# A change to a kernel

A Trainium2 kernel in raw Bass. Each change is traced through the code before it is run; then its result is given, and at the end why.

## The inputs

From the reference program:

~~~python
kernel_name = 'mk_gnn_resnorm_d2_gnn_r64_ab9b79'
~~~

The reference program's inputs, by name, type and shape:

~~~text
x: float32 [100000, 64]
src: int32 [50000]
dst: int32 [50000]
edge_attr_64: float32 [50000, 64]
edge_weight: float32 [50000]
edge_weight_n2: float32 [50000]
L0_gnn_W1: float32 [128, 128]
L0_gnn_b1: float32 [128]
L0_gnn_W2: float32 [128, 64]
L0_gnn_b2: float32 [64]
L1_gnn_Wq: float32 [4, 16, 16]
L1_gnn_Wk: float32 [4, 16, 16]
L1_gnn_Wv: float32 [4, 16, 16]
~~~

## The kernel

This version passes the check below. Parts that the changes do not touch are left out, as marked.

~~~python
from contextlib import ExitStack
import concourse.bass as bass
from concourse import mybir
F32 = mybir.dt.float32
BF16 = mybir.dt.bfloat16
I32 = mybir.dt.int32
ALU = mybir.AluOpType
ACT = mybir.ActivationFunctionType
AX_X = mybir.AxisListType.X
P = 128
G = 4
J = 8
JL = 2 * J
HELD = 32
LAG = 6
# ... lines 16 to 21 stand in the diff
    HID = W1.shape[1]
    HEADS, FH, _ = Wq.shape
    SB = E // P // G
    T = SB * G
    TF = E // P - T
    TL = T + TF
    TAIL = E - P * TL
    assert 0 < TF < G and 0 < TAIL < P
    COLS = SB * J
    REST = (N - P * COLS) // J
    assert REST * J == N - P * COLS and 0 < REST <= P
# ... lines 33 to 48 stand in the diff
    def at(i, off):
        return 4 * i + off, off % 2
    def at_last(i, off):
        return 8 * i + off, off % 8
    def exists(k, last=SB):
        return not isinstance(k, int) or 0 <= k <= last
# ... lines 55 to 58 left out
    def rows(k):
        return REST if is_tail(k) else P
    def cols(of, k):
        return of[:, T:TL + 1] if is_tail(k) else of[:, bass.ds(k * G, G)]
    def nodes_of(a, k):
        w = a.shape[1]
        if is_tail(k):
            return a[P * COLS:N, :].rearrange("(p j) w -> p (j w)", p=REST)
# ... lines 67 to 74 stand in the diff
        return P, JL
    def last_nodes(a, f):
        if isinstance(f, int) and f >= CH:
            return nodes_of(a, SB - 1 + f - CH)
        return a[0:P * COLS, :].rearrange("(p j) f -> p (j f)", p=P)[:, bass.ds(f * JL * F, JL * F)]
    def reuse(eng, semaphore, count):
        if not isinstance(count, int) or count > 0:
            eng.wait_ge(semaphore, count)
    def v3(tile, inner=F):
        return tile.rearrange("p (c f) -> p c f", f=inner)
    with ExitStack() as ctx:
        def sb(name, shape, dt=F32):
            return ctx.enter_context(nc.sbuf_tensor(name, shape, dt))
        def sem(name):
            return ctx.enter_context(nc.semaphore(name))
        def slots_of(make, name, *args, slots=2):
            return [make(f"{name}{n}", *args) for n in range(slots)]
        def for_chains(make, name, *args, slots=2):
# ... lines 93 to 99 stand in the diff
        w2 = sb("w2", [HID, F])
        w2c = sb("w2c", [HID, F])
# ... lines 102 to 108 stand in the diff
        wqT = sb("wqT", [F, F])
        wkT = sb("wkT", [F, F])
        wzv = sb("wzv", [F, 2 * F])
# ... lines 112 to 143 stand in the diff
        hT = slots_of(sb, "hT", [HID, 4 * P], slots=3)
        dev = {"e_": sb("dev_e", [P, G * F]), "n_": sb("dev_n", [P, JF])}
        sq = {"e_": sb("sq_e", [P, G * F]), "n_": sb("sq_n", [P, JF])}
        sqsum = {"e_": sb("sqsum_e", [P, G]), "n_": sb("sqsum_n", [P, J])}
        std = {"e_": sb("std_e", [P, G]), "n_": sb("std_n", [P, J])}
        rstd = {"e_": sb("rstd_e", [P, G]), "n_": sb("rstd_n", [P, J])}
# ... lines 150 to 164 left out
        b1_ps, zw_ps = banks[6][:, 0:1], banks[7][0:F, 64:64 + F]
        wqT_ps, wkT_ps = banks[7][0:F, 128:128 + F], banks[7][0:F, 192:192 + F]
        t_ps = banks[0:2]
        h_ps = banks[2:4]
        y_ps = banks[4:6]
# ... lines 170 to 179 stand in the diff
            "f_add f_sq f_sqsum f_std f_rstd f_out").split()}
        attr_in = slots_of(sem, "attr_in")
        x_loaded = slots_of(sem, "x_loaded")
        x_stored = slots_of(sem, "x_stored")
        same_stored = slots_of(sem, "same_stored", slots=4)
        same_in = slots_of(sem, "same_in", slots=4)
        got = slots_of(sem, "got", slots=4)
        node_in = slots_of(sem, "node_in", slots=4)
        x1_stored = slots_of(sem, "x1_stored", slots=4)
        f_in = slots_of(sem, "f_in", slots=8)
        f_stored = slots_of(sem, "f_stored", slots=8)
        chain = [{n: sem(f"{n}_{c}") for n in
                  ("col", "row", "same", "moved", "node", "target", "sum", "pay", "scatter", "landed")}
                 for c in ("s1", "d1", "s2")]
        block = ctx.enter_context(nc.Block())
        def all_sums_landed(eng):
# ... lines 196 to 202 stand in the diff
            return min(k, SB + 1) + 2 * min(max(k - BEHIND, 0), SB + 1)
        def quad_of(k, q):
            return quads_before(k) + q - (isinstance(k, int) and k > SB)
        def in_step(k, q):
            return exists(k) if q == 0 else exists(k - BEHIND)
        def quad(i, off, q):
# ... lines 209 to 215 left out
            return u, slot, k - BEHIND, rows(k - BEHIND), G
        def turned_before(k, q):
            if q == 1 and in_step(k, 0):
                return quad_of(k, 1)
# ... lines 220 to 236 stand in the diff
                        "(p t) -> p t", p=n)).then_inc(S["idx_loaded"], 16)
            attr_main = edge_attr[0:P * T, :].rearrange("(p t) f -> p (t f)", p=P)
            def load_attr(i, off):
                k, s = at(i, off)
                if not exists(k):
                    return
                reuse(sp, S["attr_split"], k - 1)
                if is_tail(k):
                    sp.dma_start(attr[s][:, 0:TF * F], edge_attr[P * T:P * TL, :].rearrange(
                        "(p t) f -> p (t f)", p=P)).then_inc(attr_in[s], 16)
# ... lines 247 to 264 stand in the diff
                    return
                sp.wait_ge(chain[0]["same"], k + 1)
                w = tiles(k) * (tiles(k) + 1) // 2 * P
                sp.dma_start(same_kept[bass.ds(k * P, P), 0:w], same[0][off % 4][:, 0:w]).then_inc(
# ... lines 269 to 294 stand in the diff
                sp.wait_ge(same_stored[s], 16 * ((SB - s) // 4 + 1))
            def nodes_step(i, off, stores=True):
                k = at(i, off - AHEAD)[0]
                if exists(k):
                    if not isinstance(k, int) or k >= 4:
                        sp.wait_ge(S["res"], quads_before(k + BEHIND - 3))
                    sp.dma_start(nin[(off - AHEAD) % 4][0:rows(k), :], nodes_of(table, k)).then_inc(
                        node_in[(off - AHEAD) % 4], 16)
                k = at(i, off)[0]
                if exists(k):
                    reuse(sp, chain[2]["sum"], k - 3)
                    w = tiles(k) * (tiles(k) + 1) // 2 * P
                    sp.dma_start(same[0][off % 4][:, 0:w], same_kept[bass.ds(k * P, P), 0:w]).then_inc(
                        same_in[off % 4], 16)
                k = at(i, off - BEHIND - 4)[0]
                if exists(k) and stores and not (isinstance(k, int) and k < HELD):
                    sp.wait_ge(S["n_x1"], k + 1)
                    sp.dma_start(nodes_of(x1, k), x1n[off % 4][0:rows(k), :]).then_inc(x1_stored[off % 4], 16)
# ... lines 313 to 322 left out
            sp.wait_ge(chain[2]["scatter"], 16 * (TL + 1))
            sp.wait_ge(S["n_x1"], SB + 1)
            for s in range(4):
                sp.wait_ge(x1_stored[s], 16 * ((SB - s) // 4 + 1 - HELD // 4))
            def load_last(i, off, kept=False):
# ... lines 328 to 330 left out
                sp.dma_start(rows_l[s][0:n, 0:c * F], last_nodes(acc, f)).then_inc(f_in[s], 16)
                if not kept:
                    reuse(sp, S["f_add"], f - 3)
                    sp.dma_start(x1_in[off % 4][0:n, 0:c * F], last_nodes(x1, f)).then_inc(f_in[s], 16)
# ... lines 335 to 344 left out
            for s in range(8):
                sp.wait_ge(f_stored[s], 16 * ((CH + 1 - s) // 8 + 1))
        @block.gpsimd
        def _(pool):
            nc.gpsimd.memset(ident[:, :], 0.0).then_inc(S["filled"], 1)
            nc.gpsimd.memset(earlier[:, :], 1.0).then_inc(S["filled"], 1)
            pool.wait_ge(S["filled"], 2)
            nc.gpsimd.affine_select(out=ident[:, :], in_=ident[:, :], compare_op=ALU.not_equal, fill=1.0, base=0,
                                    pattern=[[-1, P]], channel_multiplier=1).then_inc(S["ident_made"], 1)
            own = earlier[:, (G - 1) * P:G * P]
            nc.gpsimd.affine_select(out=own, in_=own, compare_op=ALU.is_ge, fill=0.0, base=0,
                                    pattern=[[-1, P]], channel_multiplier=1).then_inc(S["mask_made"], 1)
            nc.gpsimd.iota(spare_i[:, :], pattern=[[P, G]], base=N, channel_multiplier=1).then_inc(S["spare_made"], 1)
            def scatter(ch, dest, c, i, off):
                k, s = at(i, off)
                sm = chain[ch]
                pool.wait_ge(sm["pay"], k + 1)
                if not isinstance(k, int) or k > 0:
                    pool.wait_ge(sm["scatter"], 16 * G * k)
                    pool.sem_inc(sm["landed"], 1)
                for g in range(tiles(k)):
# ... lines 366 to 384 stand in the diff
                for g in range(tiles(k)):
                    n = TAIL if is_tail(k) and g == TF else P
                    nc.gpsimd.indirect_dma_start(
                        xg[off % 4][0:n, g * ROW:(g + 1) * ROW], None, table[:, :],
                        bass.IndirectOffsetOnAxis(ap=gidx[off % 4][0:n, g:g + 1], axis=0)).then_inc(got[off % 4], 16)
            def edges_step(i, off):
                k = at(i, off)[0]
                if exists(k):
                    pool.wait_ge(S["gidx"], k + 1)
                    if not isinstance(k, int) or k >= 4:
                        pool.wait_ge(S["res"], quads_before(k - 4) + 1)
# ... lines 396 to 406 left out
            def scale_last(i, off):
# ... lines 408 to 413 left out
                nc.gpsimd.tensor_tensor(t, t, rstd_l[off % 4][0:n, 0:c].unsqueeze(2).to_broadcast([n, c, F]),
                                        ALU.mult).then_inc(S["f_out"], 1)
            for n in range(8):
                scale_last(0, n - 3)
            with pool.Fori(1, CH // 8) as i:
                for n in range(8):
                    scale_last(i, n - 3)
            for f in range(CH, CH + 5):
# ... lines 422 to 432 stand in the diff
                own = slice(h * FH, (h + 1) * FH)
                act.dma_start(wq[own, own], Wq[h]).then_inc(S["w_loaded"], 16)
                act.dma_start(wk[own, own], Wk[h]).then_inc(S["w_loaded"], 16)
                act.dma_start(wzv[own, F + h * FH:F + (h + 1) * FH], Wv[h]).then_inc(S["w_loaded"], 16)
            def stage_col(c, i, off):
                k, s = at(i, off)
                reuse(act, chain[c]["node"], k - 3)
                nc.scalar.copy(col[c][off % 4][:, 0:tiles(k)], cols(idx_f[c], k)).then_inc(chain[c]["col"], 1)
            def copy_pay(c, i, off):
                k, s = at(i, off)
                act.wait_ge(chain[c]["sum"], k + 1)
                act.wait_ge(chain[c]["target"], k + 1)
# ... lines 445 to 476 stand in the diff
                    return
                reuse(act, got[off % 4], 16 * G * (i + off // 4))
                nc.scalar.copy(gidx[off % 4][:, 0:tiles(k)], cols(idx_f[1], k)).then_inc(S["gidx"], 1)
            def copy_turned(i, off, q):
# ... lines 481 to 483 left out
                act.wait_ge(S["turned"], u + 1)
                reuse(act, S["hid"], u - 1)
                nc.scalar.copy(xaT[v][:, 0:count * n], t_ps[q // 2][:, 0:count * n]).then_inc(S["turn_sb"], 1)
            def relu(i, off, q):
# ... lines 488 to 490 left out
                act.wait_ge(S["hid"], u + 1)
                reuse(act, S["y"], u - 2)
                nc.scalar.activation(hT[q][:, 0:count * n], h_ps[v][:, 0:count * n], ACT.Relu,
                                     bias=b1x[:, 0:1]).then_inc(S["hid_sb"], 1)
            def size(pre, k):
                return (P, tiles(k)) if pre == "e_" else (rows(k), J)
            def square(pre, i, off):
# ... lines 498 to 501 left out
                act.wait_ge(S["res"], quads_before(k) + 1 if pre == "e_" else quads_before(k + BEHIND + 1))
                reuse(act, S[pre + "sqsum"], k)
                nc.scalar.activation(sq[pre][0:n, 0:c * F], dev[pre][0:n, 0:c * F], ACT.Square).then_inc(S[pre + "sq"], 1)
            def root(pre, i, off):
# ... lines 506 to 509 left out
                act.wait_ge(S[pre + "sqsum"], k + 1)
                reuse(act, S[pre + "rstd"], k)
                nc.scalar.activation(std[pre][0:n, 0:c], sqsum[pre][0:n, 0:c], ACT.Sqrt, scale=1.0 / F,
                                     bias=eps[0:n, 0:1]).then_inc(S[pre + "std"], 1)
# ... lines 514 to 526 left out
                nc.scalar.copy(target[0][off % 4][:, 0:tiles(k)], cols(node_kept, k)).then_inc(chain[2]["target"], 1)
# ... lines 528 to 565 left out
            def root_last(i, off):
# ... lines 567 to 572 left out
                nc.scalar.activation(std_l[off % 4][0:n, 0:c], sqsum_l[off % 4][0:n, 0:c], ACT.Sqrt, scale=1.0 / F,
                                     bias=eps[0:n, 0:1]).then_inc(S["f_std"], 1)
# ... lines 575 to 587 left out
            with act.Fori(1, CH // 8) as i:
                for n in range(8):
                    last_step(i, n)
            for f in range(CH, CH + 6):
# ... lines 592 to 599 stand in the diff
            nc.tensor.transpose(wkT_ps, wk[:, :], ident[0:F, 0:F]).then_inc(S["fold_ps"], 1)
            pe.wait_ge(S["w_turned"], 2)
            nc.tensor.matmul(zw_ps, wqT[:, :], wkT[:, :], start=True, stop=True).then_inc(S["fold_ps"], 1)
            def turn_cols(c, i, off):
                k, s = at(i, off)
                pe.wait_ge(chain[c]["col"], k + 1)
                reuse(pe, chain[c]["same"], k - 1)
                for g in range(tiles(k)):
                    last = nc.tensor.transpose(row_ps[c][s][:, g * P:(g + 1) * P],
                                               col[c][off % 4][:, g:g + 1].to_broadcast([P, P]), ident[:, :])
                last.then_inc(chain[c]["row"], 1)
            def sum_same(sums_at, same_of, k, s):
                for a in range(tiles(k)):
                    for b in range(a, tiles(k)):
                        at_b = (b * (b + 1) // 2 + a) * P
                        for part in range(3):
                            last = nc.tensor.matmul(sums_at[:, a * F:(a + 1) * F], same_of[:, at_b:at_b + P],
# ... lines 617 to 620 left out
            def sums_step(i, off):
                for c in (0, 1):
                    if exists(at(i, off)[0]):
                        turn_cols(c, i, off)
                k, s = at(i, off - 1)
                if exists(k):
                    pe.wait_ge(S["attr_split"], k + 1)
                    for c in (0, 1):
                        pe.wait_ge(chain[c]["same"], k + 1)
                        reuse(pe, chain[c]["pay"], k - 1)
                        slot = (off - 1) % 4 if c == 0 else s
                        sum_same(sum_ps[c][s], same[c][slot], k, s).then_inc(chain[c]["sum"], 1)
# ... lines 633 to 639 left out
            def turn(i, off, q):
# ... lines 641 to 655 left out
                for c in range(count):
                    last = nc.tensor.transpose(t_ps[q // 2][:, c * n:(c + 1) * n],
# ... lines 658 to 667 left out
            def project(i, off, q):
# ... lines 669 to 673 left out
                for c in range(count):
                    last = nc.tensor.matmul(y_ps[v][0:n, c * F:(c + 1) * F], hT[q][:, c * n:(c + 1) * n], w2c[:, :],
                                            start=True, stop=True)
                last.then_inc(S["y"], 1)
            def turn_x1(i, off):
# ... lines 679 to 681 left out
                for g in range(tiles(k)):
                    last = nc.tensor.transpose(t_ps[1][0:F, g * P:(g + 1) * P], x1e[s][:, g * F:(g + 1) * F], ident[:, :])
                last.then_inc(S["x_turned"], 1)
            def project_edges(i, off):
# ... lines 686 to 690 left out
                for g in range(tiles(k)):
                    last = nc.tensor.matmul(zv_ps[:, g * 2 * F:(g + 1) * 2 * F], xeT[s][:, g * P:(g + 1) * P], wzv[:, :],
# ... lines 693 to 719 left out
            pe.wait_ge(S["weights_made"], 3)
# ... lines 721 to 728 left out
        def _(dve):
            nc.vector.memset(zeros[:, :], 0.0).then_inc(S["zero_made"], 1)
            for w in (wq, wk, wzv):
                nc.vector.memset(w[:, :], 0.0).then_inc(S["w_zero"], 1)
            nc.vector.memset(eps[:, :], EPS).then_inc(S["eps_made"], 1)
            nc.vector.memset(weight[:, TL:TL + 1], 0.0)
            dve.wait_ge(S["spare_made"], 1)
            nc.vector.tensor_copy(spare_f[:, :], spare_i[:, :]).then_inc(S["table_step"], 1)
            dve.wait_ge(S["table_step"], 1)
            dve.wait_ge(S["idx_loaded"], 16 * 12)
            for c in (0, 1):
                nc.vector.tensor_copy(idx_f[c][:, 0:TL], idx_i[c][:, 0:TL])
                nc.vector.tensor_copy(idx_f[c][:, TL:TL + 1], spare_f[:, TF:TF + 1]).then_inc(S["table_step"], 1)
            dve.wait_ge(S["table_step"], 3)
            for c in (0, 1):
                nc.vector.tensor_copy(idx_f[c][0:TAIL, TL:TL + 1],
                                      idx_i[c][0:TAIL, TL:TL + 1]).then_inc(S["table_step"], 1)
            for n, lo, hi in ((P, 0, TL), (TAIL, TL, TL + 1)):
                nc.vector.scalar_tensor_tensor(out=weight[0:n, lo:hi], in0=ew[0:n, lo:hi], scalar=float(FH) ** -0.5,
                                               in1=ew2[0:n, lo:hi], op0=ALU.mult, op1=ALU.mult)
            dve.wait_ge(S["table_step"], 5)
            for c in (0, 1):
                nc.vector.tensor_tensor(to_spare[c][:, 0:T].rearrange("p (k g) -> p k g", g=G),
                                        spare_f[:, :].unsqueeze(1).to_broadcast([P, SB, G]),
                                        idx_f[c][:, 0:T].rearrange("p (k g) -> p k g", g=G), ALU.subtract)
# ... lines 754 to 764 stand in the diff
            nc.vector.tensor_copy(wkT[:, :], wkT_ps).then_inc(S["w_turned"], 1)
# ... lines 766 to 773 stand in the diff
                dve.wait_ge(sm["row"], k + 1)
                if c == 0:
                    reuse(dve, same_stored[slot], 16 * (i + off // 4))
                reuse(dve, sm["sum"], k - (3 if c == 0 else 1))
                for b in range(t):
                    w, at_b = (b + 1) * P, b * (b + 1) // 2 * P
                    last = nc.vector.scalar_tensor_tensor(
                        out=same[c][slot][:, at_b:at_b + w], in0=row_ps[c][s][:, 0:w],
                        scalar=col[c][off % 4][:, b:b + 1], in1=earlier[:, G * P - w:G * P],
                        op0=ALU.is_equal, op1=ALU.mult, accum_out=rank[c][s][:, b:b + 1])
                last.then_inc(sm["same"], 1)
                dve.wait_ge(sm["same"], k + 1)
                nc.vector.scalar_tensor_tensor(out=move[c][s][:, 0:t], in0=rank[c][s][:, 0:t], scalar=1.5,
                                               in1=cols(to_spare[c], k), op0=ALU.is_gt,
                                               op1=ALU.mult).then_inc(sm["moved"], 1)
                dve.wait_ge(sm["moved"], k + 1)
                where = cols(node_kept, k) if c == 0 else node[:, 0:t]
                nc.vector.tensor_tensor(where, move[c][s][:, 0:t], col[c][off % 4][:, 0:t],
# ... lines 792 to 799 stand in the diff
                value, rest = value[:, 0:t, :], rest[:, 0:t, :]
                high, mid, low = (v3(parts[s][:, part, 0:t * F]) for part in range(3))
                nc.vector.tensor_copy(high, value).then_inc(S[name + "_high"], 1)
                dve.wait_ge(S[name + "_high"], k + 1)
                nc.vector.tensor_tensor(rest, value, high, ALU.subtract).then_inc(S[name + "_left"], 1)
                dve.wait_ge(S[name + "_left"], k + 1)
# ... lines 806 to 839 stand in the diff
                    return
                if pre == "e_":
                    dve.wait_ge(got[off % 4], 16 * G * (i + off // 4) + 16 * tiles(k))
                    v = v3(xg[off % 4][:, 0:tiles(k) * ROW], ROW)
# ... lines 844 to 850 stand in the diff
                    return
                u, v, k, n, c = quad(i, off, q)
                if q == 0:
                    tile, place = xg[off % 4], dev["e_"][:, :]
                else:
                    tile = nin[off % 4][:, (q - 1) * G * ROW:q * G * ROW]
                    place = dev["n_"][:, (q - 1) * G * F:q * G * F]
# ... lines 858 to 864 stand in the diff
                k = at(i, off)[0]
                if not exists(k):
                    return
                n, c = size(pre, k)
                dve.wait_ge(S[pre + "sq"], k + 1)
                reuse(dve, S[pre + "std"], k)
                nc.vector.tensor_reduce(sqsum[pre][0:n, 0:c], v3(sq[pre][0:n, 0:c * F]), AX_X,
                                        ALU.add).then_inc(S[pre + "sqsum"], 1)
            def normalize(pre, i, off, kept=False):
# ... lines 874 to 877 left out
                dve.wait_ge(S[pre + "std"], k + 1)
                nc.vector.reciprocal(rstd[pre][0:n, 0:c], std[pre][0:n, 0:c]).then_inc(S[pre + "rstd"], 1)
                dve.wait_ge(S[pre + "rstd"], k + 1)
                if pre == "e_":
                    reuse(dve, S["x_turned"], k - 1)
                    place = x1e[s][:, 0:c * F]
                elif kept or (isinstance(k, int) and k < HELD):
                    place = held[:, bass.ds(k * JF, JF)]
                else:
                    reuse(dve, x1_stored[off % 4], 16 * (i + off // 4 - HELD // 4))
                    place = x1n[off % 4][0:n, :]
                nc.vector.tensor_tensor(v3(place), v3(dev[pre][0:n, 0:c * F]),
                                        rstd[pre][0:n, 0:c].unsqueeze(2).to_broadcast([n, c, F]),
                                        ALU.mult).then_inc(S[pre + "x1"], 1)
# ... lines 892 to 1003 left out
def kernel(**inputs):
# ... lines 1005 to 1010 left out
    for name in _INS:
        a = _np.ascontiguousarray(inputs[name])
        arrays[f"in_{name}"] = a
        args.append(nc.dram_tensor(f"in_{name}", a.shape, _mybir.dt.from_np(a.dtype), kind="ExternalInput").ap())
# ... lines 1015 to 1018 left out
~~~

## The check

Each version is built for the chip and then run in the instruction-level simulator with its race detector on. The run must end, and the outputs must be finite and agree with the reference within bounds. A version can fail by a data race, a semaphore race, a deadlock, NaN or inf, wrong values, a read of memory that it has not written, or a refusal by the build. The simulator fills memory that was never written with NaN and refuses most reads of bytes that still belong to an earlier tile. The race detector takes semaphore waits and drains, with what follows from them, as order. Queue order serves between TensorE's matmuls and transposes, except in the row-tile case below; on another engine it does not order a compute instruction's write after an earlier compute instruction's read, whatever the distance. It also counts as data races, when nothing orders them, two engines on one PSUM bank and 32-partition quadrant, reads included; two matmuls from different row tiles of one tiling mode into one bank and quadrant; and two Pool instructions in which different Q7 cores both read or both write the same 16 partitions, the cores being counted from each operand's start partition. A wait on an engine's compute instruction covers its earlier compute instructions. Most reads of SBUF or PSUM bytes last written under another tensor's name are refused, padding included.

## Change 1, to the kernel above

~~~diff
--- before.py
+++ after.py
@@ -16,6 +16,9 @@
 BEHIND = 4
 AHEAD = 2
 EPS = 1e-5
+SHARED = 4
+EARLY = 32
+FROM = 48
 def build(nc, x, src, dst, edge_attr, edge_w, edge_w2, W1, b1, W2, b2, Wq, Wk, Wv, out):
     N, F = x.shape
     E = edge_attr.shape[0]
@@ -33,16 +36,19 @@
     SPARE = G * P
     JF, CH = J * F, SB // 2
     assert SB % 4 == 1 and BEHIND == 4 and HELD % 16 == 0
-    ROW = 4 * F
+    ROW = 5 * F
     RP = 792
     NT = P * RP
     assert NT >= N + SPARE and (NT - N) % 32 == 0 and RP % 4 == 0
-    ZW = 9 * F
+    ZW = 18 * F
+    ZEROED = EARLY - 2 * SHARED
     PIECES = SB // 4 - 2
-    assert RP * F % (4 * ZW) == 0 and RP * F // (4 * ZW) == PIECES
+    assert RP * F % (4 * ZW) == 0 and RP * F // (2 * ZW) == PIECES and RP % ZEROED == 0
+    assert 2 * (SB - FROM) == SB + 1 and SHARED == 4 and EARLY % 4 == 0 and FROM % 4 == 0
     BLOCKS = G * (G + 1) // 2
     table = nc.dram_tensor("table", (NT, ROW), F32).ap()
     sums = table.rearrange("n (s f) -> (n s) f", f=F)
+    early = [nc.dram_tensor(f"early_{c}", (NT, F), F32).ap() for c in "sd"]
     acc = nc.dram_tensor("acc", (NT, F), F32).ap()
     x1 = nc.dram_tensor("x1", (N, F), F32).ap()
     same_kept = nc.dram_tensor("same_kept", ((SB + 1) * P, BLOCKS * P), BF16).ap()
@@ -67,8 +73,8 @@
         return a[0:P * COLS, :].rearrange("(p j) w -> p (j w)", p=P)[:, bass.ds(k * J * w, J * w)]
     def x_place(k):
         if is_tail(k):
-            return table[P * COLS:N, :].rearrange("(p j) w -> p j w", p=REST)[:, :, 2 * F:4 * F]
-        return table[0:P * COLS, :].rearrange("(p j) w -> p j w", p=P)[:, bass.ds(k * J, J), 2 * F:4 * F]
+            return table[P * COLS:N, :].rearrange("(p j) w -> p j w", p=REST)[:, :, 0:3 * F]
+        return table[0:P * COLS, :].rearrange("(p j) w -> p j w", p=P)[:, bass.ds(k * J, J), 0:3 * F]
     def last_size(f):
         if isinstance(f, int) and f >= CH:
             return (P, J) if f == CH else (REST, J)
@@ -93,7 +99,6 @@
             return [slots_of(make, f"{name}{c}_", *args, slots=slots) for c in "sd"]
         def views(tile, n, w):
             return [tile[:, k * w:(k + 1) * w] for k in range(n)]
-        zeros = sb("zeros", [P, ZW])
         ident = sb("ident", [P, P])
         earlier = sb("earlier", [P, G * P])
         w1 = sb("w1", [2 * F, HID])
@@ -102,7 +107,7 @@
         total_w = sb("total_w", [HID, 1])
         b1c = sb("b1c", [HID, 1])
         b1x = sb("b1x", [HID, 1])
-        b2c = sb("b2c", [2 * F, 1])
+        b2c = sb("b2c", [F, 1])
         b2r = sb("b2r", [P, F])
         wq = sb("wq", [F, F])
         wk = sb("wk", [F, F])
@@ -112,32 +117,36 @@
         eps = sb("eps", [P, 1])
         idx_i = [sb("src_i", [P, TL + 1], I32), sb("dst_i", [P, TL + 1], I32)]
         idx_f = [sb("src_f", [P, TL + 1]), sb("dst_f", [P, TL + 1])]
-        to_spare = [sb("src_spare", [P, TL + 1]), sb("dst_spare", [P, TL + 1])]
         node_kept = sb("node_kept", [P, TL + 1])
         spare_i = sb("spare_i", [P, G], I32)
         spare_f = sb("spare_f", [P, G])
         ew = sb("ew", [P, TL + 1])
         ew2 = sb("ew2", [P, TL + 1])
         weight = sb("weight", [P, TL + 1])
-        attr = slots_of(sb, "attr", [P, G * F])
         col = for_chains(sb, "col", [P, G], slots=4)
         same = [slots_of(sb, "sames", [P, BLOCKS * P], BF16, slots=4),
                 slots_of(sb, "samed", [P, BLOCKS * P], BF16)]
         parts = slots_of(sb, "parts", [P, 3, G * F], BF16)
-        left = sb("left", [P, G * F])
         rank = for_chains(sb, "rank", [P, G])
         move = for_chains(sb, "move", [P, G])
         node = sb("node", [P, G])
         target = for_chains(sb, "target", [P, G], I32, slots=4)
-        pay = for_chains(sb, "pay", [P, G * F], slots=4)
         gidx = slots_of(sb, "gidx", [P, G], I32, slots=4)
-        edge_rows = sb("edge_rows", [P, 4 * JL * F])
+        edge_rows = sb("edge_rows", [P, 4 * G * ROW])
         node_rows = sb("node_rows", [P, 4 * J * ROW])
         node_out = sb("node_out", [P, 4 * JL * F])
         held = sb("held", [P, HELD * JF])
+        zeros = held[:, 0:ZW]
+        to_spare = [held[:, ZW + c * (TL + 1):ZW + (c + 1) * (TL + 1)] for c in (0, 1)]
+        quads = views(held[:, HELD * JF - 7 * G * F:], 7, G * F)
+        attr, left = quads[0:2], quads[2]
+        pay = [slots_of(sb, "pay", [P, G * F], slots=4), quads[3:7]]
+        assert ZW + 2 * (TL + 1) <= HELD * JF - 7 * G * F
         xg, nin = views(edge_rows, 4, G * ROW), views(node_rows, 4, J * ROW)
         x1n = views(node_out, 4, JF)
-        x_in, x_b = views(node_out, 8, JF)[0:2], views(node_out, 4, 2 * JF)[1:3]
+        x_in = [v3(t, JF) for t in views(node_rows, 4, 2 * JF)[0:2]]
+        early_in = [v3(t, JF) for t in views(node_rows, 4, 2 * JF)[2:4]]
+        x_b = [node_rows[:, 8 * JF + h * 3 * JF:8 * JF + (h + 1) * 3 * JF] for h in range(2)]
         total_x = slots_of(sb, "total_x", [P, J])
         mean_x = slots_of(sb, "mean_x", [P, J])
         xaT = slots_of(sb, "xaT", [2 * F, 4 * P])
@@ -170,10 +179,10 @@
         zv_ps = banks[6]
         pay_ps = banks[7]
         S = {name: sem(name) for name in (
-            "zero_made sums_zeroed spare_zeroed acc_zeroed consts w_loaded w_zero w_turned idx_loaded filled ident_made mask_made "
-            "spare_made table_step tables_made eps_made fold_ps weights_made w2_tot x_made x_tot x_mean x_dev "
+            "zero_made early_s_zeroed early_d_zeroed sums_zeroed spare_zeroed b2_spread acc_zeroed consts w_loaded w_zero w_turned idx_loaded filled ident_made mask_made "
+            "spare_made table_step tables_made eps_made fold_ps weights_made w2_tot x_made early_added x_tot x_mean x_dev "
             "attr_high attr_left attr_mid attr_split msg_high msg_left msg_mid msg_split "
-            "e_added n_added turned turn_sb hid hid_sb y res "
+            "e_summed n_summed e_added n_added turned turn_sb hid hid_sb y res "
             "e_sq e_sqsum e_std e_rstd e_x1 "
             "n_sq n_sqsum n_std n_rstd n_x1 "
             "x_turned x_turn_sb zv qk alpha alpha_w msg msg_tot msg_dev gidx "
@@ -196,7 +205,8 @@
             eng.wait_ge(chain[0]["scatter"], 16 * (TL + 1))
             eng.wait_ge(chain[1]["scatter"], 16 * (TL + 1))
             for s in range(2):
-                eng.wait_ge(x_stored[s], 16 * ((SB - s) // 2 + 1))
+                eng.wait_ge(x_stored[s], 16 * (SB - FROM))
+            eng.wait_ge(S["acc_zeroed"], 16 * PIECES)
         def quads_before(k):
             if not isinstance(k, int):
                 return 3 * k - 2 * BEHIND
@@ -220,17 +230,20 @@
             return quad_of(k - 1, 2) if in_step(k - 1, 1) else quads_before(k)
         @block.sync
         def _(sp):
-            def clear_sums(quarter):
-                place = table.rearrange("(p r) w -> p r w", p=P)[:, quarter * RP // 4:(quarter + 1) * RP // 4, 0:2 * F]
-                sp.dma_start(place, zeros[:, 0:2 * F].unsqueeze(1).to_broadcast([P, RP // 4, 2 * F])).then_inc(
+            def clear_early(c, first, runs):
+                place = early[c].rearrange("n f -> (n f)").rearrange("(p r w) -> p r w", p=P, w=ZW)
+                sp.dma_start(place[:, first:first + runs, :],
+                             zeros[:, :].unsqueeze(1).to_broadcast([P, runs, ZW])).then_inc(
+                                 S["early_d_zeroed" if c else "early_s_zeroed"], 16)
+            def clear_sums(piece):
+                n = RP // ZEROED
+                place = table.rearrange("(p r) w -> p r w", p=P)[:, bass.ds(piece * n, n), 3 * F:5 * F]
+                sp.dma_start(place, zeros[:, 0:2 * F].unsqueeze(1).to_broadcast([P, n, 2 * F])).then_inc(
                     S["sums_zeroed"], 16)
             def clear_acc(piece):
                 place = acc.rearrange("n f -> (n f)").rearrange("(p r w) -> p r w", p=P, w=ZW)
-                sp.dma_start(place[:, bass.ds(piece * 4, 4), :],
-                             zeros[:, :].unsqueeze(1).to_broadcast([P, 4, ZW])).then_inc(S["acc_zeroed"], 16)
-            sp.wait_ge(S["zero_made"], 1)
-            clear_sums(0)
-            clear_sums(1)
+                sp.dma_start(place[:, bass.ds(piece * 2, 2), :],
+                             zeros[:, :].unsqueeze(1).to_broadcast([P, 2, ZW])).then_inc(S["acc_zeroed"], 16)
             for of, a in ((idx_i[0], src), (idx_i[1], dst), (ew, edge_w), (ew2, edge_w2)):
                 for n, lo, hi in ((P, 0, T), (P, T, TL), (TAIL, TL, TL + 1)):
                     sp.dma_start(of[0:n, lo:hi], a[P * lo:P * lo + n * (hi - lo)].rearrange(
@@ -247,18 +260,23 @@
                     sp.dma_start(attr[s][0:TAIL, TF * F:(TF + 1) * F], edge_attr[P * TL:E, :]).then_inc(attr_in[s], 16)
                 else:
                     sp.dma_start(attr[s][:, :], attr_main[:, bass.ds(k * G * F, G * F)]).then_inc(attr_in[s], 16)
-            def load_x(i, off):
-                k, s = at(i, off)
-                if not exists(k):
-                    return
+            def load_x(i, off, h):
+                n = at(i, off)[0] - FROM
+                if isinstance(n, int) and not 0 <= n <= SB - FROM - 1:
+                    return
+                k = 2 * n + h
                 reuse(sp, S["x_made"], k - 1)
-                sp.dma_start(x_in[s][0:rows(k), :], nodes_of(x, k)).then_inc(x_loaded[s], 16)
-            def store_x(i, off):
-                k, s = at(i, off)
-                if not exists(k):
-                    return
+                sp.dma_start(x_in[h][0:rows(k), 0, :], nodes_of(x, k)).then_inc(x_loaded[h], 16)
+                reuse(sp, S["early_added"], k - 1)
+                for c in (0, 1):
+                    sp.dma_start(early_in[h][0:rows(k), c, :], nodes_of(early[c], k)).then_inc(x_loaded[h], 16)
+            def store_x(i, off, h):
+                n = at(i, off)[0] - FROM
+                if isinstance(n, int) and not 0 <= n <= SB - FROM - 1:
+                    return
+                k = 2 * n + h
                 sp.wait_ge(S["x_dev"], k + 1)
-                sp.dma_start(x_place(k), v3(x_b[s][0:rows(k), :], 2 * F)).then_inc(x_stored[s], 16)
+                sp.dma_start(x_place(k), v3(x_b[h][0:rows(k), :], 3 * F)).then_inc(x_stored[h], 16)
             def store_same(i, off):
                 k, s = at(i, off)
                 if not exists(k):
@@ -269,26 +287,49 @@
                     same_stored[off % 4], 16)
             load_attr(0, 0)
             load_attr(0, 1)
-            clear_sums(2)
-            clear_sums(3)
-            load_x(0, 0)
-            sp.dma_start(table[N:NT, :].rearrange("(p r) w -> p r w", p=32)[:, :, 2 * F:4 * F],
-                         zeros[0:32, 0:2 * F].unsqueeze(1).to_broadcast([32, (NT - N) // 32, 2 * F])).then_inc(S["spare_zeroed"], 16)
-            sp.wait_ge(S["sums_zeroed"], 16 * 4)
-            def sums_step(i, off):
+            sp.wait_ge(S["zero_made"], 1)
+            runs = RP * F // ZW
+            clear_early(0, 0, runs)
+            def sums_step(i, off, stream=False):
                 load_attr(i, off + 2)
-                load_x(i, off + 1)
-                store_x(i, off - 2)
+                if stream:
+                    for h in (0, 1):
+                        load_x(i, off + 1, h)
+                    for h in (0, 1):
+                        store_x(i, off - 2, h)
                 store_same(i, off - 1)
-            for n in range(4):
+            for n in range(SHARED):
                 sums_step(0, n)
-            with sp.Fori(1, PIECES) as i:
-                clear_acc(i - 1)
+                clear_early(1, n * runs // SHARED, runs // SHARED)
+                if n > 0:
+                    sp.wait_ge(chain[1]["scatter"], 16 * G * n)
+            sp.dma_start(table[N:NT, :].rearrange("(p r) w -> p r w", p=32)[:, :, 0:3 * F],
+                         zeros[0:32, 0:3 * F].unsqueeze(1).to_broadcast([32, (NT - N) // 32, 3 * F])).then_inc(
+                S["spare_zeroed"], 16)
+            with sp.Fori(1, 2) as i:
                 for n in range(4):
                     sums_step(i, n)
-            clear_acc(PIECES - 1)
-            for k in range(4 * PIECES, SB + 3):
-                sums_step(0, k)
+            with sp.Fori(2, EARLY // 4) as i:
+                for n in range(4):
+                    sums_step(i, n)
+                    sp.wait_ge(chain[1]["scatter"], 16 * G * (4 * i + n - 1))
+                    clear_sums(4 * i + n - 2 * SHARED)
+            with sp.Fori(EARLY // 4, FROM // 4 - 1) as i:
+                clear_acc(2 * i - EARLY // 2)
+                clear_acc(2 * i - EARLY // 2 + 1)
+                for n in range(4):
+                    sums_step(i, n)
+            done = 2 * (FROM // 4 - 1) - EARLY // 2
+            for k in range(FROM - 4, FROM + 4):
+                sums_step(0, k, stream=True)
+            with sp.Fori(FROM // 4 + 1, SB // 4 - 1) as i:
+                clear_acc(i - (FROM // 4 + 1) + done)
+                for n in range(4):
+                    sums_step(i, n, stream=True)
+            for n in range(done + SB // 4 - 1 - (FROM // 4 + 1), PIECES):
+                clear_acc(n)
+            for k in range(SB // 4 * 4 - 4, SB + 3):
+                sums_step(0, k, stream=True)
             all_sums_landed(sp)
             sp.wait_ge(chain[0]["sum"], SB + 1)
             for s in range(4):
@@ -366,19 +407,29 @@
                     nc.gpsimd.indirect_dma_start(
                         dest[:, :], bass.IndirectOffsetOnAxis(ap=target[c][off % 4][:, g:g + 1], axis=0),
                         pay[c][off % 4][:, g * F:(g + 1) * F], None, compute_op=ALU.add).then_inc(sm["scatter"], 16)
-            def sums_step(i, off):
+            def shared_step(n):
+                reuse(pool, chain[1]["scatter"], 16 * G * n)
+                scatter(0, early[0], 0, 0, n)
+                pool.wait_ge(chain[0]["scatter"], 16 * G * (n + 1))
+                scatter(1, early[0], 1, 0, n)
+            def sums_step(i, off, dest):
                 for c in (0, 1):
-                    scatter(c, sums, c, i, off)
-            pool.wait_ge(S["sums_zeroed"], 16 * 4)
-            for n in range(4):
-                sums_step(0, n)
-            with pool.Fori(1, SB // 4) as i:
-                for n in range(4):
-                    sums_step(i, n)
+                    scatter(c, dest[c], c, i, off)
+            pool.wait_ge(S["early_s_zeroed"], 16)
+            for n in range(SHARED):
+                shared_step(n)
+            pool.wait_ge(chain[1]["scatter"], 16 * G * SHARED)
+            pool.wait_ge(S["early_d_zeroed"], 16 * SHARED)
+            with pool.Fori(1, EARLY // 4) as i:
+                for n in range(4):
+                    sums_step(i, n, early)
+            pool.wait_ge(S["sums_zeroed"], 16 * ZEROED)
+            with pool.Fori(EARLY // 4, SB // 4) as i:
+                for n in range(4):
+                    sums_step(i, n, [sums, sums])
             for k in range(SB // 4 * 4, SB + 1):
-                sums_step(0, k)
+                sums_step(0, k, [sums, sums])
             all_sums_landed(pool)
-            pool.wait_ge(S["acc_zeroed"], 16 * PIECES)
             pool.wait_ge(S["spare_zeroed"], 16)
             def gather(i, off):
                 k, s = at(i, off)
@@ -422,11 +473,10 @@
                 scale_last(0, f - 3)
         @block.scalar
         def _(act):
-            act.dma_start(w1[0:F, :], W1[F:2 * F, :]).then_inc(S["consts"], 16)
-            act.dma_start(w1[F:2 * F, :], W1[0:F, :]).then_inc(S["consts"], 16)
+            act.dma_start(w1[:, :], W1).then_inc(S["consts"], 16)
             act.dma_start(w2[:, :], W2).then_inc(S["consts"], 16)
             act.dma_start(b1c[:, :], b1.rearrange("(h o) -> h o", o=1)).then_inc(S["consts"], 16)
-            act.dma_start(b2c[F:2 * F, :], b2.rearrange("(h o) -> h o", o=1)).then_inc(S["consts"], 16)
+            act.dma_start(b2c[:, :], b2.rearrange("(h o) -> h o", o=1)).then_inc(S["consts"], 16)
             act.dma_start(b2r[:, :], b2.rearrange("(o f) -> o f", o=1).to_broadcast([P, F])).then_inc(S["consts"], 16)
             act.wait_ge(S["w_zero"], 3)
             for h in range(HEADS):
@@ -445,32 +495,41 @@
                 reuse(act, chain[c]["landed"], k - 3)
                 w = tiles(k) * F
                 nc.scalar.copy(pay[c][off % 4][:, 0:w], sum_ps[c][s][:, 0:w]).then_inc(chain[c]["pay"], 1)
-            def sums_step(i, off):
+            def sums_step(i, off, stream=False):
                 for c in (0, 1):
                     if exists(at(i, off)[0]):
                         stage_col(c, i, off)
                 for c in (0, 1):
                     if exists(at(i, off - 1)[0]):
                         copy_pay(c, i, off - 1)
-                if exists(at(i, off - 1)[0]):
-                    centre_x(i, off - 1)
-            def centre_x(i, off):
-                k, s = at(i, off)
+                if stream:
+                    for h in (0, 1):
+                        centre_x(i, off - 1, h)
+            def centre_x(i, off, h):
+                m = at(i, off)[0] - FROM
+                if isinstance(m, int) and not 0 <= m <= SB - FROM - 1:
+                    return
+                k = 2 * m + h
                 n = rows(k)
                 act.wait_ge(S["x_mean"], k + 1)
                 for j in range(J):
-                    last = nc.scalar.activation(x_b[s][0:n, (2 * j + 1) * F:(2 * j + 2) * F],
-                                                x_b[s][0:n, 2 * j * F:(2 * j + 1) * F], ACT.Identity,
-                                                bias=mean_x[s][0:n, j:j + 1])
+                    last = nc.scalar.activation(x_b[h][0:n, 3 * j * F:(3 * j + 1) * F],
+                                                x_b[h][0:n, (3 * j + 1) * F:(3 * j + 2) * F], ACT.Identity,
+                                                bias=mean_x[h][0:n, j:j + 1])
                 last.then_inc(S["x_dev"], 1)
             act.wait_ge(S["tables_made"], 1)
             for n in range(4):
                 sums_step(0, n)
-            with act.Fori(1, SB // 4) as i:
+            with act.Fori(1, FROM // 4) as i:
                 for n in range(4):
                     sums_step(i, n)
+            for k in range(FROM, FROM + 4):
+                sums_step(0, k, stream=True)
+            with act.Fori(FROM // 4 + 1, SB // 4) as i:
+                for n in range(4):
+                    sums_step(i, n, stream=True)
             for k in range(SB // 4 * 4, SB + 2):
-                sums_step(0, k)
+                sums_step(0, k, stream=True)
             def stage_gidx(i, off):
                 k, s = at(i, off)
                 if not exists(k):
@@ -592,8 +651,8 @@
                 last_step(0, f)
         @block.tensor
         def _(pe):
-            pe.wait_ge(S["consts"], 16 * 6)
-            nc.tensor.matmul(b1_ps, w1[F:2 * F, :], b2c[F:2 * F, 0:1], start=True, stop=True).then_inc(S["fold_ps"], 1)
+            pe.wait_ge(S["consts"], 16 * 5)
+            nc.tensor.matmul(b1_ps, w1[0:F, :], b2c[:, 0:1], start=True, stop=True).then_inc(S["fold_ps"], 1)
             pe.wait_ge(S["w_loaded"], 16 * 3 * HEADS)
             pe.wait_ge(S["ident_made"], 1)
             nc.tensor.transpose(wqT_ps, wq[:, :], ident[0:F, 0:F])
@@ -754,11 +813,14 @@
                 last = nc.vector.tensor_tensor(to_spare[c][:, T:TL + 1], spare_f[:, 0:TF + 1],
                                                idx_f[c][:, T:TL + 1], ALU.subtract)
             last.then_inc(S["tables_made"], 1)
-            dve.wait_ge(S["consts"], 16 * 6)
+            dve.wait_ge(S["consts"], 16 * 5)
             nc.vector.tensor_reduce(total_w[:, :], w2[:, :], AX_X, ALU.add).then_inc(S["w2_tot"], 1)
             dve.wait_ge(S["w2_tot"], 1)
             nc.vector.scalar_tensor_tensor(out=w2c[:, :], in0=total_w[:, 0:1].to_broadcast([HID, F]), scalar=-1.0 / F,
                                            in1=w2[:, :], op0=ALU.mult, op1=ALU.add).then_inc(S["weights_made"], 1)
+            for h in (0, 1):
+                last = nc.vector.tensor_copy(v3(x_in[h][:, 1, :]), b2r[:, :].unsqueeze(1).to_broadcast([P, J, F]))
+            last.then_inc(S["b2_spread"], 1)
             dve.wait_ge(S["fold_ps"], 2)
             nc.vector.tensor_tensor(b1x[:, :], b1c[:, :], b1_ps, ALU.subtract).then_inc(S["weights_made"], 1)
             nc.vector.tensor_copy(wqT[:, :], wqT_ps).then_inc(S["w_turned"], 1)
@@ -766,8 +828,9 @@
             dve.wait_ge(S["fold_ps"], 3)
             nc.vector.tensor_copy(wzv[:, 0:F], zw_ps).then_inc(S["weights_made"], 1)
             dve.wait_ge(S["tables_made"], 1)
+            dve.wait_ge(S["b2_spread"], 1)
             dve.wait_ge(S["mask_made"], 1)
-            def compare(c, i, off, part):
+            def compare(c, i, off, late):
                 k, s = at(i, off)
                 sm, t = chain[c], tiles(k)
                 slot = off % 4 if c == 0 else s
@@ -792,8 +855,8 @@
                                         ALU.add).then_inc(sm["node"], 1)
                 dve.wait_ge(sm["node"], k + 1)
                 reuse(dve, sm["landed"], k - 3)
-                nc.vector.tensor_scalar(out=target[c][off % 4][:, 0:t], in0=where, scalar1=4.0, scalar2=float(part),
-                                        op0=ALU.mult, op1=ALU.add).then_inc(sm["target"], 1)
+                nc.vector.tensor_scalar(out=target[c][off % 4][:, 0:t], in0=where, scalar1=5.0 if late else 1.0,
+                                        scalar2=3.0 + c if late else 0.0, op0=ALU.mult, op1=ALU.add).then_inc(sm["target"], 1)
             def split(name, value, rest, i, off):
                 k, s = at(i, off)
                 t = tiles(k)
@@ -806,34 +869,53 @@
                 nc.vector.tensor_copy(mid, rest).then_inc(S[name + "_mid"], 1)
                 dve.wait_ge(S[name + "_mid"], k + 1)
                 nc.vector.tensor_tensor(low, rest, mid, ALU.subtract).then_inc(S[name + "_split"], 1)
-            def sums_step(i, off):
+            def make_rows(i, off, h):
+                m = at(i, off)[0] - FROM
+                if isinstance(m, int) and not 0 <= m <= SB - FROM - 1:
+                    return
+                k = 2 * m + h
+                n = rows(k)
+                row = v3(x_b[h][0:n, :], 3 * F)
+                dve.wait_ge(x_loaded[h], 16 * 3 * (m + 1))
+                reuse(dve, x_stored[h], 16 * m)
+                nc.vector.tensor_reduce(row[:, :, F:2 * F], x_in[h][0:n, :, :].rearrange("p s (j f) -> p j f s", f=F),
+                                        AX_X, ALU.add).then_inc(S["x_made"], 1)
+                nc.vector.tensor_reduce(row[:, :, 2 * F:3 * F],
+                                        early_in[h][0:n, :, :].rearrange("p s (j f) -> p j f s", f=F),
+                                        AX_X, ALU.add).then_inc(S["early_added"], 1)
+                dve.wait_ge(S["x_made"], k + 1)
+                nc.vector.tensor_reduce(total_x[h][0:n, :], row[:, :, F:2 * F], AX_X, ALU.add).then_inc(S["x_tot"], 1)
+                dve.wait_ge(S["x_tot"], k + 1)
+                reuse(dve, S["x_dev"], k - 1)
+                nc.vector.tensor_scalar(out=mean_x[h][0:n, :], in0=total_x[h][0:n, :], scalar1=-1.0 / F, scalar2=None,
+                                        op0=ALU.mult).then_inc(S["x_mean"], 1)
+            def sums_step(i, off, late, stream=False):
                 k, s = at(i, off)
                 m = 2 * i + off // 2
                 dve.wait_ge(attr_in[s], 16 * (m + 1) + 16 * is_tail(k))
                 for c in (0, 1):
                     reuse(dve, chain[c]["sum"], k - 1)
                 split("attr", v3(attr[s][:, :]), v3(left[:, :]), i, off)
-                compare(0, i, off, 0)
-                compare(1, i, off, 1)
-                dve.wait_ge(x_loaded[s], 16 * (m + 1))
-                reuse(dve, x_stored[s], 16 * m)
-                n = rows(k)
-                x_row = v3(x_b[s][0:n, :], 2 * F)[:, :, 0:F]
-                nc.vector.tensor_tensor(x_row, v3(x_in[s][0:n, :]), b2r[0:n, :].unsqueeze(1).to_broadcast([n, J, F]),
-                                        ALU.add).then_inc(S["x_made"], 1)
-                dve.wait_ge(S["x_made"], k + 1)
-                nc.vector.tensor_reduce(total_x[s][0:n, :], x_row, AX_X, ALU.add).then_inc(S["x_tot"], 1)
-                dve.wait_ge(S["x_tot"], k + 1)
-                reuse(dve, S["x_dev"], k - 1)
-                nc.vector.tensor_scalar(out=mean_x[s][0:n, :], in0=total_x[s][0:n, :], scalar1=-1.0 / F, scalar2=None,
-                                        op0=ALU.mult).then_inc(S["x_mean"], 1)
+                compare(0, i, off, late)
+                compare(1, i, off, late)
+                if stream:
+                    for h in (0, 1):
+                        make_rows(i, off, h)
             for n in range(4):
-                sums_step(0, n)
-            with dve.Fori(1, SB // 4) as i:
-                for n in range(4):
-                    sums_step(i, n)
+                sums_step(0, n, False)
+            with dve.Fori(1, EARLY // 4) as i:
+                for n in range(4):
+                    sums_step(i, n, False)
+            with dve.Fori(EARLY // 4, FROM // 4) as i:
+                for n in range(4):
+                    sums_step(i, n, True)
+            for k in range(FROM, FROM + 4):
+                sums_step(0, k, True, stream=True)
+            with dve.Fori(FROM // 4 + 1, SB // 4) as i:
+                for n in range(4):
+                    sums_step(i, n, True, stream=True)
             for k in range(SB // 4 * 4, SB + 1):
-                sums_step(0, k)
+                sums_step(0, k, True, stream=True)
             def add_sums(pre, i, off):
                 k = at(i, off)[0]
                 if not exists(k):
@@ -844,7 +926,10 @@
                 else:
                     dve.wait_ge(node_in[off % 4], 16 * (i + off // 4 + 1))
                     v = v3(nin[off % 4][0:rows(k), :], ROW)
-                nc.vector.tensor_tensor(v[:, :, F:2 * F], v[:, :, 0:F], v[:, :, F:2 * F],
+                nc.vector.tensor_tensor(v[:, :, 3 * F:4 * F], v[:, :, 3 * F:4 * F], v[:, :, 4 * F:5 * F],
+                                        ALU.add).then_inc(S[pre + "summed"], 1)
+                dve.wait_ge(S[pre + "summed"], k + 1)
+                nc.vector.tensor_tensor(v[:, :, 2 * F:3 * F], v[:, :, 2 * F:3 * F], v[:, :, 3 * F:4 * F],
                                         ALU.add).then_inc(S[pre + "added"], 1)
             def add_residual(i, off, q):
                 if quad(i, off, q) is None:
@@ -858,7 +943,7 @@
                 reuse(dve, S["e_x1" if q == 0 else "n_x1"], k)
                 dve.wait_ge(S["y"], u + 1)
                 nc.vector.tensor_tensor(v3(place[0:n, 0:c * F]), v3(y_ps[v][0:n, 0:c * F]),
-                                        v3(tile[0:n, 0:c * ROW], ROW)[:, :, 3 * F:4 * F], ALU.add).then_inc(S["res"], 1)
+                                        v3(tile[0:n, 0:c * ROW], ROW)[:, :, 0:F], ALU.add).then_inc(S["res"], 1)
             def size(pre, k):
                 return (P, tiles(k)) if pre == "e_" else (rows(k), J)
             def sum_squares(pre, i, off):
~~~

### Trace

1. Hunks in order.
 - Constants SHARED, EARLY and FROM; ROW 4F to 5F; ZW 9F to 18F; new DRAM `early` tensors; `x_place` columns 0:3F.
 - SBUF: `zeros`, `to_spare`, `attr`, `left` and `pay[1]` become views of `held`. `x_in`, `early_in` and `x_b` become views of `node_rows`. `edge_rows` and `node_rows` are resized.
 - Semaphores: `early_s_zeroed`, `early_d_zeroed`, `b2_spread`, `early_added`, `e_summed`, `n_summed`. `all_sums_landed` changes its counts.
 - Sync: clears are spread over steps, and `load_x`/`store_x` handle two row groups per step from FROM.
 - Pool: shared steps, then early, then `sums`. Scalar: w1 unswapped, `centre_x` per h. Tensor: b1 fold operands. Vector: `late` targets, `make_rows`, `add_sums` in two adds.

2. Sizes. `RP * F // (2 * ZW) == PIECES` gives 792/36 = 22, so SB // 4 = 24 and SB = 97. ZEROED = 24 and 792/24 = 33. 2·(97−48) = 98 = SB+1. The asserts are consistent. With JF = 8F, `node_rows` holds 20 JF and `x_b` ends at 14 JF. `held` is 256F; zeros take 18F, to_spare 782 words and the quads the last 28F, which fits. SBUF growth is −9−8−4−16+16+32 = +11F words less 782 words, which is small or negative.

3. Clear counts. `clear_early(0, 0, 44)` gives 16, and four pieces of 11 runs give 64 = 16·SHARED. `clear_sums(4 * i + n - 8)` for i = 2..7 covers pieces 0..23, so 16·24 is met. `clear_acc`: i = 8..10 gives 0..5; i = 13..22 gives 6..15; the Python loop gives 16..21. That is 22 pieces, matching PIECES.

4. Is the startup free of a cycle? At n = 3 Sync waits `chain[1]["scatter"]` ≥ 192, which is step 2. Attr for step 2 was issued at Sync step 0, and Pool needs only `early_s_zeroed`. Pool's later wait on `early_d_zeroed` ≥ 64 needs the clear issued at n = 3 before that wait. In the loop i = 2..7, step K waits for scatters 0..K−2 while attr up to K+2 is already requested. `sums_zeroed` is complete after K = 31, before Pool needs it at step 32. No cycle here.

5. Shared scatters: do both chains adding into `early[0]` collide? `reuse(pool, chain[1]["scatter"], 16 * G * n)` and `pool.wait_ge(chain[0]["scatter"], 16 * G * (n + 1))` put full completion counts between them, which is what the Trainium skill's DMA page asks for around accumulating DMAs. Closed by those lines.

6. Targets: early uses 1·node + 0. Late uses 5·node + 3 + c into `sums` with ROW = 5F. Both sides switch at step 32. The values stay below 2^24.

7. Layout: a row is [centred, x+b2, early, s, d]. `add_sums` forms s+d, waits `summed`, then adds it to early. The pair at F:3F is now (x, sums), which agrees with unswapped w1. The transposing lines themselves are left out.

8. Are scatters into `early` landed before Sync reads it? The first read is at Sync step 47, after `load_attr` of 49 waited `attr_split` ≥ 48. Vector had then seen sum ≥ 46, so pay ≥ 44, so `landed` ≥ 40 on both chains. That covers steps 0..31.

9. Streaming counters. In `load_x` and `store_x`, `n = at(i, off)[0] - FROM` and `k = 2 * n + h`. Sync step K calls `load_x(i, off + 1, h)`, so it loads group m = K−47; it then calls `store_x(i, off - 2, h)`, so it stores group K−50. Vector step K calls `make_rows(i, off, h)`, so it makes group K−48.

10. By hand.
 - Sync 47 loads m = 0 (k = 0, 1). Counts −1 and 0 are skipped.
 - Sync 48 loads m = 1. For k = 2, `reuse(sp, S["x_made"], k - 1)` waits for 1; for k = 3 it waits for 2. Vector 48 makes m = 0 with x_stored count 0, skipped. `x_made` reaches 2, so Sync 48 passes. Its store index is −2, which returns.
 - Sync 49 loads m = 2. For k = 4 it waits `x_made` ≥ 3.

11. Who raises `x_made` to 3? Only `make_rows` with k = 2, at Vector step 49, m = 1, h = 0. It first runs `dve.wait_ge(x_loaded[h], 16 * 3 * (m + 1))` = 96, met once the loads from Sync 48 land. Then comes `reuse(dve, x_stored[h], 16 * m)`, that is `x_stored[0]` ≥ 16.

12. Who raises `x_stored[0]` to 16? Only `store_x` for n = 0, where off − 2 = 48, at Sync step 50. Sync is still inside step 49's first `load_x`, which precedes every store of steps 49 and 50. Step 49's own store has n = −1 and would return anyway. The cycle is Sync 49 → `x_made` 3 → Vector 49 → `x_stored[0]` 16 → Sync 50.

13. Could the previous shape refute this count? There, step K loaded K+1 and waited for row group K−1, which needed the store of K−3, issued at Sync step K−1. Slots alternated by step. Now each slot h is reused every step, so making m−1 needs the store of m−2, issued at step K+1 while the load sits at step K. The slack went from one step ahead to one step late, and no other increment of either semaphore is printed.

14. Remaining places. `total_x[h]` reuse is ordered through the `x_stored`, `x_dev`, `x_mean` chain. The `zeros` readers are covered by `acc_zeroed`, and by Pool's `spare_zeroed` wait before the gathers that precede `held` writes. `to_spare` reads end in `moved`, which Vector waits on. Whether the message split uses `left` while `held` slots 28..31 are written lies in left-out lines, and it would come after the stall.

15. Weighing: steps 4 to 8 show no earlier fault. The cycle of step 12 uses plain integer counts in unrolled code and does not depend on timing. The forecast is a hang at Sync step 49, with Vector in `make_rows` for k = 2.

Verdict before the run: it deadlocks (chance of passing: 4 in 100).

### Result

The version deadlocked.

~~~text
DeadlockException: Deadlock detected!
simulate(): machine quiescent with 20 timeline(s) still parked — deadlock:
  core 0 I-1673: parked on SemWait { wait: SyncWait { sync_type: semaphore, id: 220, ant_name: Some("pay_s1"), wait_mode: sem_ge_reg, wait_value: None, wait_reg: Some("Pool_tmp_1669") }, receive_overhead_ns: 8 }
  core 0 I-2510: parked on SemWait { wait: SyncWait { sync_type: semaphore, id: 125, ant_name: Some("x_mean"), wait_mode: sem_ge_imm, wait_value: Some(3), wait_reg: None }, receive_overhead_ns: 8 }
  core 0 I-398: parked on SemWait { wait: SyncWait { sync_type: semaphore, id: 122, ant_name: Some("x_made"), wait_mode: sem_ge_imm, wait_value: Some(3), wait_reg: None }, receive_overhead_ns: 0 }
[cut]
~~~

## Trying a fix

Steps 11 and 12 found it. I-398, parked on `x_made` at 3, is Sync's `load_x` for k = 4. I-2510, parked on `x_mean` at 3, is Scalar's `centre_x` for k = 2. I-1673, Pool on `pay_s1`, fits the stall behind them. The rest is cut.

~~~diff
--- before.py
+++ after.py
@@ -295,7 +295,7 @@
                 if stream:
                     for h in (0, 1):
+                        store_x(i, off - 1, h)
+                    for h in (0, 1):
                         load_x(i, off + 1, h)
-                    for h in (0, 1):
-                        store_x(i, off - 2, h)
                 store_same(i, off - 1)
             for n in range(SHARED):
~~~

Sync step K now stores group K−49 before loading K−47. The load waits for `make_rows` of K−48, which needs just that store. The store needs Scalar's `centre_x` at step K, fed by Vector step K−1, whose rows Sync loaded at K−2. All 49 groups are stored by step 97, so final counts hold. The chief risk is a second fault behind the stall: left-out message lines may write `left` over `held` slots. Chance of passing: 77 in 100.

The patched version passed the check.

The pass confirms that storing group K−49 ahead of loading K−47 cures the cycle; the patched version was not run on a chip. Every part of the change stays. The last trip of `range(SB // 4 * 4 - 4, SB + 3)` issues nothing, which is harmless. The forecast's `left` risk was a guess at left-out lines, and the pass does not bear it out.

## Why change 1 failed

The rule comes from the code: a wait never ends when its count depends, directly or through another engine's wait, on an increment that only a later instruction of the waiter's own queue makes. Here the path from Sync's wait on `x_made` to its own later store runs through Vector's wait on `x_stored[0]`. Before the change, the two slots alternated by step, so the store that a load's wait depended on had been issued one Sync step earlier. A chip would hang too; the Trainium skill's page on debugging hangs lists unsatisfiable semaphore waits as a cause.

The trace in hindsight. The forecast was right. Steps 10 to 12 decided it, and they hold. Step 13's comparison with the older one-group schedule recounts correctly. Step 2's "782 words" holds: it needs TF = 2, and the printed E = 50000 gives TF = 390 − 388 = 2. Step 7 (transposing lines) and step 14 (message split) rested on left-out lines. The deadlock does not settle those doubts; the patched version, which leaves these lines unchanged, passes the check with them. The trace named no second fault, and the run showed none.

To carry over. When a change alters how often a slot is refilled, or the step at which it is loaded, made or stored, recount for the queue that issues both loads and stores whether the store that frees a slot is issued before the load whose wait depends on it.
